# A change to a kernel

A Trainium2 kernel in Tile for eight cores. Each change is traced through the code before it is run; then its result is given, and at the end why.

## The inputs

From the reference program:

~~~python
kernel_name = 'mk_seq_preln_d1_jaxref_r2_aa6592'
_drawn_inputs = setup_float32
def setup_float32(seed: int=0):
    np.random.seed(seed)
    _w = jnp.asarray
    def _L0_attn_setup():
        import jax, jax.numpy as jnp
        import numpy as np
        BATCH, SEQ, D_MODEL = (4, 1024, 512)
        D_STATE, D_CONV = (16, 4)
        def _silu(u):
            return u * jax.nn.sigmoid(u)
        key = jax.random.key(0)
        ks = jax.random.split(key, 6)
        s = 0.02
        x = jax.random.normal(ks[0], (BATCH, SEQ, D_MODEL), jnp.float32)
        in_proj_w = jax.random.normal(ks[1], (2 * D_MODEL, D_MODEL), jnp.float32) * s
        conv_w = jax.random.normal(ks[2], (D_MODEL, D_CONV), jnp.float32) * s
        conv_b = jax.random.normal(ks[3], (D_MODEL,), jnp.float32) * s
        x_proj_w = jax.random.normal(ks[4], (2 * D_STATE + 1, D_MODEL), jnp.float32) * s
        A_log = jnp.log(jnp.broadcast_to(jnp.arange(1, D_STATE + 1, dtype=jnp.float32), (D_MODEL, D_STATE)))
        D_param = jnp.ones((D_MODEL,), jnp.float32)
        out_proj_w = jax.random.normal(ks[5], (D_MODEL, D_MODEL), jnp.float32) * s
        return {'x': x, 'in_proj_w': in_proj_w, 'conv_w': conv_w, 'conv_b': conv_b, 'x_proj_w': x_proj_w, 'A_log': A_log, 'D_param': D_param, 'out_proj_w': out_proj_w}
    _L0_attn_in = _L0_attn_setup()
    def _L0_ffn_setup():
        import jax, jax.numpy as jnp
        import numpy as np
        TOP_K = 2
        EPS = 1e-10
        key = jax.random.key(0)
        k1, k2, k3, k4 = jax.random.split(key, 4)
        B, S, H, E = (4, 1024, 512, 8)
        tokens = jax.random.normal(k1, (B, S, H), dtype=jnp.float32)
        router_w = jax.random.normal(k2, (E, H), dtype=jnp.float32) * (1.0 / np.sqrt(H))
        router_b = jax.random.normal(k3, (E,), dtype=jnp.float32) * 0.01
        expert_weights = jax.random.normal(k4, (E, H, H), dtype=jnp.float32) * (1.0 / np.sqrt(H))
        return {'tokens': tokens, 'router_w': router_w, 'router_b': router_b, 'expert_weights': expert_weights}
    _L0_ffn_in = _L0_ffn_setup()
    _d = {'L0_attn_x': _L0_attn_in['x'], 'L0_attn_in_proj_w': _L0_attn_in['in_proj_w'], 'L0_attn_conv_w': _L0_attn_in['conv_w'], 'L0_attn_conv_b': _L0_attn_in['conv_b'], 'L0_attn_x_proj_w': _L0_attn_in['x_proj_w'], 'L0_attn_A_log': _L0_attn_in['A_log'], 'L0_attn_D_param': _L0_attn_in['D_param'], 'L0_attn_out_proj_w': _L0_attn_in['out_proj_w'], 'L0_ffn_router_w': _L0_ffn_in['router_w'], 'L0_ffn_router_b': _L0_ffn_in['router_b'], 'L0_ffn_expert_weights': _L0_ffn_in['expert_weights']}
    _x0 = _d['L0_attn_x']
    _d['L0_attn_x'] = jax.random.normal(jax.random.fold_in(jax.random.key(0), 1), (8, 1024, 512), dtype=_x0.dtype)
    del _x0
    return _d
def setup_float32(seed=0):
    import zlib
    import numpy as np
    out = dict(_drawn_inputs(seed))
    spreads = {'L0_attn_D_param': (1.0, 0.6)}
    factors = {'L0_attn_in_proj_w': 2.886,
     'L0_attn_conv_w': 3.533,
     'L0_attn_conv_b': 3.38,
     'L0_attn_x_proj_w': 8.0,
     'L0_attn_A_log': 8.0,
     'L0_attn_out_proj_w': 2.727}
    for name, (base, spread) in spreads.items():
        noise = np.random.default_rng([zlib.crc32(name.encode()), seed]).standard_normal(out[name].shape)
        drawn = base * np.exp(spread * noise) if base else spread * noise
        out[name] = jnp.asarray(drawn.astype(out[name].dtype))
    for name, factor in factors.items():
        out[name] = (out[name] * factor).astype(out[name].dtype)
    return out
def setup_inputs():
    return {k: jnp.asarray(v).astype(jnp.bfloat16) for k, v in setup_float32(0).items()}
~~~

## The kernel

This version passes the check below.

~~~python
from contextlib import ExitStack
from concourse import mybir, bass
import concourse.tile as tile
from concourse.libnrt import PhysicalAddress, logical_to_physical_core_id, get_dma_mask_from_physical
BF = mybir.dt.bfloat16
F32 = mybir.dt.float32
U32 = mybir.dt.uint32
ALU = mybir.AluOpType
AF = mybir.ActivationFunctionType
ET = mybir.EngineType
L, D, NS, NE, DT = 1024, 512, 16, 8, 4
CHUNKS = [384, 384, 256]
PIECES = [3, 3, 1, 1]
LA, LAG, NDBD, NH, STAG, HST, REST = 12, 8, 28, 5, 12, 18, 10
LM = max(CHUNKS)
LN_EPS = 1e-5
EPS = 1e-10
def input_shard_spec():
    return {"L0_attn_x": (("core_a", "core_b", "hbm"), None, None)}
def route(arm, r_src, r_dst):
    base = arm.logical - arm.logical % 8
    s = logical_to_physical_core_id(base + r_src, arm.node_id_4)
    d = logical_to_physical_core_id(base + r_dst, arm.node_id_4)
    pa = PhysicalAddress.from_phys(d, node_id=arm.node_id_4)
    return pa, get_dma_mask_from_physical(s, d)
class Streams:
    def __init__(self):
        self.items = []
    def add(self, gen, delay=1):
        self.items.append([gen, delay])
    def tick(self):
        for it in list(self.items):
            it[1] -= 1
            if it[1] <= 0:
                try:
                    it[1] = next(it[0]) or 1
                except StopIteration:
                    self.items.remove(it)
    def drain(self, n=2000):
        while self.items:
            self.tick()
            n -= 1
            assert n, "streams stuck"
class Banks:
    def __init__(self, pool):
        self.pool, self.tags, self.count, self.owner, self.turn = pool, ["mm"], {}, {}, 0
    def free(self):
        return any(self.count.get(t, 0) < 2 for t in self.tags)
    def take(self, shape, dtype=F32):
        self.turn += 1
        order = self.tags[self.turn % len(self.tags):] + self.tags[:self.turn % len(self.tags)]
        tag = min(order, key=lambda t: self.count.get(t, 0))
        self.count[tag] = self.count.get(tag, 0) + 1
        assert self.count[tag] <= 2
        tl = self.pool.tile(shape, dtype, name=tag, tag=tag, bufs=2)
        self.owner[id(tl)] = (tag, tl)
        return tl
    def drop(self, tl):
        tag, _ = self.owner.pop(id(tl))
        self.count[tag] -= 1
    @property
    def live(self):
        return sum(self.count.values())
def kernel(tc, ins, outs):
    nc = tc.nc
    V, A, P, T, S = nc.vector, nc.scalar, nc.gpsimd, nc.tensor, nc.sync
    x_in = ins["L0_attn_x"]
    out = outs[0]
    NCH = len(CHUNKS)
    NL = L // 128
    starts = [sum(CHUNKS[:i]) for i in range(NCH)]
    with (
        tc.sbuf_pool(name="const", bufs=1) as cp,
        tc.sbuf_pool(name="work", bufs=1) as wp,
        tc.psum_pool(name="psum", bufs=1) as pp,
        tc.tile_pool(name="dram", bufs=1, space=bass.MemoryType.DRAM) as dp,
    ):
        def w_tile(shape, dtype, name, bufs):
            return wp.tile(shape, dtype, name=name, tag=name, bufs=bufs)
        resp = [cp.tile([128, n, D], BF, name=f"x{i}") for i, n in enumerate(PIECES)]
        xt = res = [resp[i][:, j] for i, n in enumerate(PIECES) for j in range(n)]
        win = cp.tile([128, DT, 2 * D], BF, name="win")
        cw = cp.tile([128, DT, 4], BF, name="cw")
        cb = cp.tile([128, DT], BF, name="cb")
        alog = cp.tile([128, DT, NS], BF, name="alog")
        dpar = cp.tile([128, DT], BF, name="dpar")
        wxr = cp.tile([33, D], BF, name="wxr")
        wo = cp.tile([128, DT, D], BF, name="wo")
        rwr = cp.tile([NE, D], BF, name="rwr")
        rb = cp.tile([1, NE], BF, name="rb")
        wexp = cp.tile([128, NE, DT, D], BF, name="wexp")
        ident = cp.tile([128, 128], BF, name="ident")
        identf = cp.tile([128, 128], F32, name="identf")
        zero = cp.tile([128, 128], BF, name="zero")
        ones = cp.tile([128, 128], BF, name="ones")
        epst = cp.tile([128, 1], F32, name="epst")
        iota = cp.tile([128, 2, NE], F32, name="iota")
        carry = cp.tile([128, DT, NS], BF, name="carry")
        cbf = cp.tile([128, DT], F32, name="cbf")
        nega = cp.tile([128, DT, NS], F32, name="nega")
        cdiag = cp.tile([128, DT, 4, 128], BF, name="cdiag")
        ddiag = cp.tile([128, DT, 128], BF, name="ddiag")
        wx = cp.tile([128, DT, 33], BF, name="wx")
        rw = cp.tile([128, DT, NE], BF, name="rw")
        mhi = cp.tile([128, DT, NE], BF, name="mhi")
        mlo = cp.tile([128, DT, NE], BF, name="mlo")
        srep = cp.tile([128, NE], F32, name="srep")
        rbrep = cp.tile([128, NE], F32, name="rbrep")
        xrh = cp.tile([128, NL, NE], BF, name="xrh")
        xrl = cp.tile([128, NL, NE], BF, name="xrl")
        xs = cp.tile([128, DT, 4 + LM], BF, name="xs")
        banks = Banks(pp)
        bg = Streams()
        st = [dict() for _ in CHUNKS]
        live = {}
        daq = []
        wd = [NS * n for n in CHUNKS]
        zd = [None] + [dp.tile([128, wd[c] + 1], BF, name=f"zd{c}") for c in range(1, NCH)]
        x2live, kpos, moeq = [0], [0], [0]
        def load_x(t):
            S.dma_start(out=xt[t], in_=x_in[0, t * 128:(t + 1) * 128, :])
        def early_loads():
            for t in range(CHUNKS[0] // 128):
                load_x(t)
            S.dma_start_transpose(win[:, :, 0:D], ins["L0_attn_in_proj_w"][0:D, :])
            S.dma_start(out=wxr[:], in_=ins["L0_attn_x_proj_w"][:, :])
            S.dma_start(out=cw[:], in_=ins["L0_attn_conv_w"].rearrange("(t p) k -> p t k", p=128))
            with nc.allow_non_contiguous_dma(reason="small per-channel vectors"):
                S.dma_start(out=cb[:], in_=ins["L0_attn_conv_b"].rearrange("(t p) -> p t", p=128))
                S.dma_start(out=dpar[:], in_=ins["L0_attn_D_param"].rearrange("(t p) -> p t", p=128))
            S.dma_start(out=alog[:], in_=ins["L0_attn_A_log"].rearrange("(t p) n -> p t n", p=128))
            S.dma_start_transpose(win[:, :, D:2 * D], ins["L0_attn_in_proj_w"][D:2 * D, :])
            for t in range(CHUNKS[0] // 128, NL):
                load_x(t)
        lt = {}
        def late_loads():
            yield 10
            for c in range(1, NCH):
                with nc.allow_non_contiguous_dma(reason="one element a row"):
                    S.dma_start(out=zd[c][:, wd[c]:wd[c] + 1], in_=zero[:, 0:1])
                for q in range(4):
                    w = wd[c] // 4
                    S.dma_start(out=zd[c][:, q * w:(q + 1) * w].rearrange("p (j w) -> p j w", w=128),
                                in_=zero[:].unsqueeze(1).to_broadcast([128, w // 128, 128]))
                    yield 1
            S.dma_start(out=rwr[:], in_=ins["L0_ffn_router_w"][:, :])
            S.dma_start(out=rb[:], in_=ins["L0_ffn_router_b"].rearrange("(o e) -> o e", o=1))
            lt["won"] = w_tile([128, DT, D], BF, "xe", 3)
            S.dma_start(out=lt["won"][:], in_=ins["L0_attn_out_proj_w"].rearrange("(t p) d -> p t d", p=128))
            yield 2
            for h in range(2):
                lt["xT", h] = w_tile([128, DT, L // 2], BF, "xe", 3)
                S.dma_start_transpose(lt["xT", h][:], x_in[0, h * (L // 2):(h + 1) * (L // 2), :])
                yield 2
            S.dma_start_transpose(wo[:], ins["L0_attn_out_proj_w"][:, :])
            yield 2
            bg.add(setup_router(), 4)
            for e in range(NE):
                S.dma_start(out=wexp[:, e], in_=ins["L0_ffn_expert_weights"][e].rearrange("(t p) d -> p t d", p=128))
                yield 2
        def early_consts():
            A.preload_act_table_set("natural_log_exp_and_others")
            P.memset(ident[:], 0.0)
            P.affine_select(out=ident[:], in_=ident[:], compare_op=ALU.not_equal, fill=1.0, base=0,
                            pattern=[[-1, 128]], channel_multiplier=1)
            P.memset(epst[:], LN_EPS)
            P.memset(ones[:], 1.0)
            P.memset(zero[:], 0.0)
            P.memset(xs[:, :, 0:4], 0.0)
            for e in range(NE):
                P.memset(iota[:, :, e:e + 1], float(e))
            P.tensor_copy(identf[:], ident[:])
        def diag_consts():
            for dt in range(DT):
                P.affine_select(out=cdiag[:, dt], in_=cw[:, dt].unsqueeze(2).to_broadcast([128, 4, 128]),
                                compare_op=ALU.is_equal, fill=0.0, base=0, pattern=[[0, 4], [-1, 128]], channel_multiplier=1)
            P.affine_select(out=ddiag[:], in_=dpar[:].unsqueeze(2).to_broadcast([128, DT, 128]),
                            compare_op=ALU.is_equal, fill=0.0, base=0, pattern=[[0, DT], [-1, 128]], channel_multiplier=1)
        spare = []
        def spin(n):
            for _ in range(0 if kpos[0] == NK - 1 and moeq[0] < NL - CHUNKS[-1] // 128 else n):
                T.matmul(spare[-1], ident[:], ident[:], start=True, stop=True)
        def lag(n):
            yield n + min(4, (len(daq) + 1) // 2)
        def need_bank():
            while not banks.free():
                yield 1
        def setup_router():
            yield from need_bank()
            ps = banks.take([128, DT, NE], BF)
            for dt in range(DT):
                T.transpose(ps[:, dt], rwr[:, dt * 128:(dt + 1) * 128], ident[0:NE, 0:NE])
            yield 1
            A.copy(rw[:], ps[:])
            banks.drop(ps)
            yield 2
            yield from need_bank()
            ps = banks.take([128, DT + 2, NE])
            for dt in range(DT):
                for ot in range(DT):
                    T.matmul(ps[:, dt], lt["won"][:, ot, dt * 128:(dt + 1) * 128], rw[:, ot], start=ot == 0, stop=ot == DT - 1)
            for dt in range(DT):
                T.matmul(ps[:, DT], ones[:], rw[:, dt], start=dt == 0, stop=dt == DT - 1)
            T.matmul(ps[:, DT + 1], ones[0:1, :], rb[:], start=True, stop=True)
            yield 2
            A.copy(mhi[:], ps[:, 0:DT])
            A.copy(srep[:], ps[:, DT])
            A.copy(rbrep[:], ps[:, DT + 1])
            yield 4
            V.tensor_tensor(mlo[:], ps[:, 0:DT], mhi[:], ALU.subtract)
            banks.drop(ps)
            yield 1
            yield from need_bank()
            ps = banks.take([128, NL, NE])
            for t in range(NL):
                h, o = divmod(t, NL // 2)
                for dt in range(DT):
                    T.matmul(ps[:, t], lt["xT", h][:, dt, o * 128:(o + 1) * 128], rw[:, dt], start=dt == 0, stop=dt == DT - 1)
                if t % 2:
                    yield 1
            yield 1
            A.copy(xrh[:], ps[:])
            yield 12
            V.tensor_tensor(xrl[:], ps[:], xrh[:], ALU.subtract)
            banks.drop(ps)
        def head(c):
            first = c == 0
            Lc, l0 = CHUNKS[c], starts[c]
            NT = Lc // 128
            s = st[c]
            mv = w_tile([128, NT, 2], F32, "mv", 2)
            r = w_tile([128, NT], F32, "rstd", 2)
            for t in range(NT):
                bs = w_tile([128, 6], F32, "bs", 4)
                V.bn_stats(bs[:], xt[l0 // 128 + t])
                V.bn_aggr(mv[:, t], bs[:])
                yield 1
            yield 1
            while live.get("hold"):
                yield 1
            A.activation(r[:], mv[:, :, 1], AF.Ln, bias=epst[:])
            A.activation(r[:], r[:], AF.Exp, scale=-0.5)
            if first:
                A.preload_act_table_set("silu_and_others")
            yield from lag(1)
            xnT = w_tile([128, DT, Lc], BF, "xnT", 2)
            tps, xns = {}, {}
            for t in range(NT + 2):
                if t < NT:
                    xns[t] = w_tile([128, D], BF, "xn", 3)
                    V.tensor_scalar(xns[t][:], xt[l0 // 128 + t], mv[:, t, 0:1], r[:, t:t + 1], ALU.subtract, ALU.mult)
                if not first:
                    if t < NT:
                        S.dma_start_transpose(xnT[:, :, t * 128:(t + 1) * 128], xns[t][:])
                    else:
                        yield 1
                    yield 1
                    continue
                if 1 <= t <= NT:
                    yield from need_bank()
                    if first:
                        spin(9)
                    tps[t - 1] = banks.take([128, DT, 128], BF)
                    for dt in range(DT):
                        T.transpose(tps[t - 1][:, dt], xns[t - 1][:, dt * 128:(dt + 1) * 128], ident[:])
                if t >= 2:
                    (V.tensor_copy if first and t % 2 else A.copy)(xnT[:, :, (t - 2) * 128:(t - 1) * 128], tps[t - 2][:])
                    banks.drop(tps[t - 2])
                yield 1
            if first:
                V.tensor_copy(cbf[:], cb[:])
                ps = banks.take([128, DT, 64], BF)
                for dt in range(DT):
                    T.transpose(ps[:, dt, 0:33], wxr[:, dt * 128:(dt + 1) * 128], ident[0:33, 0:33])
                V.tensor_copy(wx[:], ps[:, :, 0:33])
                banks.drop(ps)
            else:
                Lp = CHUNKS[c - 1]
            while live.get("convdone", -1) < c - 1:
                yield 1
            if not first:
                V.tensor_copy(xs[:, :, 0:4], xs[:, :, Lp:Lp + 4])
            pend = None
            def evac():
                et, ps = pend
                (V.tensor_copy if first and et % 2 else A.copy)(xs[:, et, 4:4 + Lc], ps[:])
                banks.drop(ps)
            def proj(off):
                yield from need_bank()
                ps = banks.take([128, Lc])
                for dt in range(DT):
                    T.matmul(ps[:], win[:, dt, off:off + 128], xnT[:, dt], start=dt == 0, stop=dt == DT - 1)
                    if dt == 1 and not first:
                        yield 1
                return ps
            for et in range(DT):
                ps = yield from proj(et * 128)
                if pend:
                    evac()
                pend = (et, ps)
                yield 1
            evac()
            yield 1
            xc = s["xc"] = w_tile([128, DT, Lc], BF, "xc", 3)
            zs = s["zs"] = w_tile([128, DT, Lc], BF, "zs", 3)
            def conv(et):
                yield from need_bank()
                ps = banks.take([128, Lc])
                for k in range(4):
                    T.matmul(ps[:], cdiag[:, et, k], xs[:, et, 1 + k:1 + k + Lc], start=k == 0, stop=k == 3)
                A.activation(xc[:, et], ps[:], AF.Silu, bias=cbf[:, et:et + 1])
                banks.drop(ps)
            def zproj(et):
                yield from need_bank()
                ps = banks.take([128, Lc])
                for dt in range(DT):
                    T.matmul(ps[:], win[:, dt, D + et * 128:D + (et + 1) * 128], xnT[:, dt], start=dt == 0, stop=dt == DT - 1)
                if first:
                    V.tensor_copy(zs[:, et], ps[:])
                else:
                    A.activation(zs[:, et], ps[:], AF.Silu)
                banks.drop(ps)
            def silus(fs):
                while live.get("hold") or len(daq) > 1 or kpos[0] < live.get("rest", 0):
                    yield 1
                live["hold"] = True
                A.preload_act_table_set("silu_and_others")
                if c == 1:
                    z0 = st[0]["zs"]
                    A.activation(z0[:], z0[:], AF.Silu)
                    live["z0"] = True
                for f in fs:
                    if f is zproj:
                        live["convdone"] = c
                    for et in range(DT):
                        yield from f(et)
                        yield 1 + et % 2
                A.preload_act_table_set("natural_log_exp_and_others")
                live["hold"] = False
                live["rest"] = kpos[0] + REST
            if first:
                for et in range(DT):
                    yield from conv(et)
                A.preload_act_table_set("natural_log_exp_and_others")
                for et in range(DT):
                    yield from zproj(et)
                live["convdone"] = 0
            else:
                yield from silus([conv, zproj])
            if not first:
                xcT = s["xcT"] = w_tile([128, NT, D], BF, "xcT", 3)
                for dt in range(DT):
                    S.dma_start_transpose(xcT[:, :, dt * 128:(dt + 1) * 128], xc[:, dt])
            yield 1
            yield from need_bank()
            pr = banks.take([128, NT, 33])
            for t in range(NT):
                for dt in range(DT):
                    T.matmul(pr[:, t], xc[:, dt, t * 128:(t + 1) * 128], wx[:, dt], start=dt == 0, stop=dt == DT - 1)
            yield 1
            sq, sa = w_tile([128, NT, 1], F32, "sq", 2), w_tile([128, NT, 1], F32, "sa", 2)
            A.activation(sa[:], pr[:, :, 32:33], AF.Abs)
            A.activation(sa[:], sa[:], AF.Exp, scale=-1.0)
            A.activation(sa[:], sa[:], AF.Ln, bias=1.0)
            yield from lag(1)
            yield from need_bank()
            pc = banks.take([NS, Lc])
            for dt in range(DT):
                T.matmul(pc[:], wx[:, dt, NS:2 * NS], xc[:, dt], start=dt == 0, stop=dt == DT - 1)
            yield 1
            V.scalar_tensor_tensor(sq[:], pr[:, :, 32:33], 0.0, sa[:], ALU.max, ALU.add)
            dB = s["dB"] = w_tile([128, NS, NT], BF, "dB", 3)
            V.tensor_tensor(dB[:].rearrange("p n t -> p t n"), pr[:, :, 0:NS], sq[:].to_broadcast([128, NT, NS]), ALU.mult)
            banks.drop(pr)
            ct = w_tile([NS, Lc], BF, "ct", 1)
            A.copy(ct[:], pc[:])
            banks.drop(pc)
            cd = dp.tile([NS, Lc], BF, name=f"cd{c}")
            S.dma_start(out=cd[:], in_=ct[:])
            s["cd"], s["crep"] = cd, []
            bg.add(dbd_stream(c))
            bg.add(crep_stream(c))
            if first:
                bg.tick()
            yield 1
            yield from need_bank()
            dr = banks.take([128, Lc])
            for t in range(NT):
                T.matmul(dr[:, t * 128:(t + 1) * 128], sq[:, t].to_broadcast([128, 128]), identf[:], start=True, stop=True)
            if first:
                xcT = s["xcT"] = w_tile([128, NT, D], BF, "xcT", 3)
            s["yg"] = w_tile([128, DT, Lc], BF, "yg", 2)
            def xtr(t):
                ps = banks.take([128, DT, 128], BF)
                for dt in range(DT):
                    T.transpose(ps[:, dt], xc[:, dt, t * 128:(t + 1) * 128], ident[:])
                return ps
            def xcp(t, ps):
                (V.tensor_copy if first else A.copy)(xcT[:, t], ps[:].rearrange("p a b -> p (a b)"))
                banks.drop(ps)
            if first:
                A.activation(nega[:], alog[:], AF.Exp)
                V.tensor_scalar(nega[:], nega[:], -1.0, None, ALU.mult)
            yield 1
            o = 0 if first else 1
            dl = s["dl"] = w_tile([128, o + Lc], F32, "dl", 3)
            if o:
                A.mul(dl[:, 0:1], epst[:], 0.0)
            A.copy(dl[:, o:o + Lc], dr[:])
            banks.drop(dr)
            yield 1
            if first:
                for t in range(NT):
                    yield from need_bank()
                    ps = xtr(t)
                    yield 1
                    xcp(t, ps)
            s["ready"] = True
        def crep_stream(c):
            s = st[c]
            for n in range(0, NS, 2):
                while c and live.get("crepfree", 0) <= c * 8 + n // 2 - 9:
                    yield 1
                cr = w_tile([128, 2, CHUNKS[c]], BF, "crep", 9)
                for j in range(2):
                    S.dma_start(out=cr[:, j], in_=s["cd"][n + j:n + j + 1, :].to_broadcast([128, CHUNKS[c]]))
                s["crep"].append(cr)
                if c:
                    yield 1
            if c == 0:
                bg.add(late_loads())
        def dbd_stream(c):
            s = st[c]
            s["dbd"] = {}
            NT = CHUNKS[c] // 128
            if c:
                with nc.allow_non_contiguous_dma(reason="diagonal elements"):
                    S.dma_start(out=zd[c][:, 0:wd[c]].rearrange("p (j w) -> p j w", w=128)[:, :, 0],
                                in_=s["dB"][:].rearrange("p n t -> p (n t)"))
                view = zd[c][:].flatten()[0:128 * wd[c]].rearrange("(p w) -> p w", w=wd[c])
            for n in range(NS):
                while c * NS + n - NDBD >= live.get("dbdfree", 0):
                    yield 1
                db = w_tile([128, NT, 128], BF, "dbd", NDBD)
                if c:
                    S.dma_start(out=db[:].rearrange("p t w -> p (t w)"), in_=view[:, n * NT * 128:(n + 1) * NT * 128])
                else:
                    P.affine_select(out=db[:], in_=s["dB"][:, n, :].unsqueeze(2).to_broadcast([128, NT, 128]),
                                    compare_op=ALU.is_equal, fill=0.0, base=0,
                                    pattern=[[0, NT], [-1, 128]], channel_multiplier=1)
                s["dbd"][n] = db
                if n >= 5 or c:
                    left = 64 * c - kpos[0] - 6
                    yield max(1, min(4, left // (NS - n))) if c else 1
        KEYS = [(c, dt, n) for c in range(NCH) for dt in range(DT) for n in range(NS)]
        NK = len(KEYS)
        def bgen(k):
            if k >= NK:
                return
            c, dt, n = KEYS[k]
            s, Lc = st[c], CHUNKS[c]
            while n not in s["dbd"]:
                bg.tick()
            b = live["b", k] = pp.tile([128, 512], F32, name="b", tag="b", bufs=2)
            o = 1 if c else 0
            if c:
                T.matmul(b[:, 0:1], ident[:], carry[:, dt, n:n + 1], start=True, stop=True)
            for t in range(Lc // 128):
                T.matmul(b[:, o + t * 128:o + (t + 1) * 128], s["xcT"][:, t, dt * 128:(dt + 1) * 128], s["dbd"][n][:, t], start=True, stop=True)
            if c == 0 and not banks.live:
                spare[0] = b[:, 384:512]
                spin(1)
            if dt == DT - 1:
                live["dbdfree"] = c * NS + n + 1
        def da_flush():
            for _ in range(2):
                if daq and not live.get("hold"):
                    da(daq.pop(0))
        def da(k):
            if k >= NK:
                return
            c, dt, n = KEYS[k]
            W = CHUNKS[c] + (c > 0)
            dA = live["dA", k] = w_tile([128, W], F32, "dA", LA + 2)
            A.activation(dA[:], st[c]["dl"][:, 0:W], AF.Exp, scale=nega[:, dt, n:n + 1])
        def scan(k):
            c, dt, n = KEYS[k]
            Lc = CHUNKS[c]
            if n % 2 == 0:
                live["h", k // 2] = live["hs", k // 2] = w_tile([128, 2, Lc + (c > 0)], BF, "h", NH)
            h = live["h", k // 2]
            W = Lc + (c > 0)
            V.tensor_tensor_scan(h[:, n % 2], live.pop(("dA", k))[:], live.pop(("b", k))[:, 0:W], 0.0, ALU.mult, ALU.add)
        def save(k):
            c, dt, n = KEYS[k]
            if n % 2 and c < NCH - 1:
                A.copy(carry[:, dt, n - 1:n + 1], live["hs", k // 2][:, :, CHUNKS[c] - (c == 0)])
            live.pop(("hs", k // 2), None)
        def hmul(k):
            c, dt, n = KEYS[k]
            hc = live["hc", k // 2] = w_tile([128, 2, CHUNKS[c]], BF, "hc", NH)
            E = V if k == NK - 1 else P
            E.tensor_tensor(hc[:], live.pop(("h", k // 2))[:, :, (c > 0):], st[c]["crep"][n // 2][:], ALU.mult)
            if dt == DT - 1:
                live["crepfree"] = c * 8 + n // 2 + 1
        def ysum(k):
            if not 0 <= k < NK:
                return
            c, dt, n = KEYS[k]
            if n == 0:
                live["y", c, dt] = pp.tile([128, CHUNKS[c]], F32, name="y", tag="y", bufs=2)
                T.matmul(live["y", c, dt][:], ddiag[:, dt], st[c]["xc"][:, dt], start=True, stop=False)
            y = live["y", c, dt]
            T.matmul(y[:], ident[:], live["hc", k // 2][:, n % 2], start=False, stop=n == NS - 1)
            if n == NS - 1:
                live["gate"] = (c, dt)
        def gate():
            if "gate" in live:
                while not live.get("z0"):
                    bg.tick()
                    da_flush()
                c, dt = live.pop("gate")
                V.tensor_tensor(st[c]["yg"][:, dt], live.pop(("y", c, dt))[:], st[c]["zs"][:, dt], ALU.mult)
                if dt == DT - 1:
                    bg.add(post(c), 2)
        def chain(c, t, tail):
            s = st[c]
            gt = starts[c] // 128 + t
            ts = slice(t * 128, (t + 1) * 128)
            sm = lambda n, name, d=F32: w_tile([128, n], d, name, 3)
            while x2live[0] >= 2 and not tail:
                yield 1
            x2live[0] += 1
            xtag = "y" if tail else "x2"
            x2 = pp.tile([128, D], F32, name=xtag, tag=xtag, bufs=2)
            T.matmul(x2[:], ident[:], xt[gt], start=True, stop=False)
            for dt in range(DT):
                T.matmul(x2[:], s["yg"][:, dt, ts], wo[:, dt], start=False, stop=dt == DT - 1)
            yield 1
            yield from need_bank()
            lg = banks.take([128, NE])
            T.matmul(lg[:], ident[:], xrh[:, gt], start=True, stop=False)
            T.matmul(lg[:], ident[:], xrl[:, gt], start=False, stop=False)
            for dt in range(DT):
                T.matmul(lg[:], s["yg"][:, dt, ts], mhi[:, dt], start=False, stop=False)
                T.matmul(lg[:], s["yg"][:, dt, ts], mlo[:, dt], start=False, stop=dt == DT - 1)
            if tail:
                spin(16)
            yield 2
            bs, mv = w_tile([128, 6], F32, "bs2", 3), sm(2, "mv2")
            V.bn_stats(bs[:], x2[:])
            V.bn_aggr(mv[:], bs[:])
            yield 1
            while live.get("hold"):
                yield 1
            r, nmr, lt1, lgs = sm(1, "r2"), sm(1, "nmr"), sm(NE, "lt1"), sm(NE, "lgs")
            A.activation(r[:], mv[:, 1:2], AF.Ln, bias=epst[:])
            V.scalar_tensor_tensor(lt1[:], srep[:], mv[:, 0:1], lg[:], ALU.mult, ALU.subtract, reverse1=True)
            banks.drop(lg)
            A.activation(r[:], r[:], AF.Exp, scale=-0.5)
            yield from lag(1)
            V.scalar_tensor_tensor(nmr[:], mv[:, 0:1], -1.0, r[:], ALU.mult, ALU.mult)
            V.scalar_tensor_tensor(lgs[:], lt1[:], r[:], rbrep[:], ALU.mult, ALU.add)
            yield 1
            xn = w_tile([128, D], BF, "xn2", 2)
            A.activation(xn[:], x2[:], AF.Identity, bias=nmr[:], scale=r[:])
            m8, ix, negm = sm(8, "m8"), sm(8, "ix", U32), sm(1, "negm")
            V.max(m8[:], lgs[:])
            if tail:
                spin(12)
            yield from lag(1)
            A.mul(negm[:], m8[:, 0:1], -1.0)
            V.max_index(ix[:], m8[:], lgs[:])
            yield from need_bank()
            tp = banks.take([128, DT, 128], BF)
            for ht in range(DT):
                T.transpose(tp[:, ht], xn[:, ht * 128:(ht + 1) * 128], ident[:])
            while live.get("hold"):
                yield 1
            ex, sz, e2 = sm(NE, "ex"), sm(2, "sz"), sm(2, "e2")
            A.activation(ex[:], lgs[:], AF.Exp, bias=negm[:], accum_out=sz[:, 1:2])
            A.activation(e2[:], m8[:, 0:2], AF.Exp, bias=negm[:], accum_out=sz[:, 0:1])
            yield from lag(1)
            mk = w_tile([128, 2, NE], F32, "mk", 3)
            yield 1
            V.tensor_tensor(mk[:], iota[:], ix[:, 0:2].unsqueeze(2).to_broadcast([128, 2, NE]), ALU.is_equal)
            xnT = w_tile([128, DT, 128], BF, "xn2T", 2)
            A.copy(xnT[:], tp[:])
            banks.drop(tp)
            yield 1
            s_, Z = sz[:, 0:1], sz[:, 1:2]
            dm, g, cc, cf = sm(2, "dm"), sm(1, "g"), sm(2, "cc2"), sm(NE, "cf", BF)
            V.scalar_tensor_tensor(dm[:, 0:1], Z, EPS, s_, ALU.mult, ALU.add)
            V.scalar_tensor_tensor(dm[:, 1:2], dm[:, 0:1], EPS, s_, ALU.mult, ALU.max)
            yield 1
            V.reciprocal(dm[:], dm[:])
            if tail:
                spin(12)
            V.tensor_scalar(g[:], dm[:, 0:1], s_, EPS, ALU.mult, ALU.mult)
            V.tensor_scalar(cc[:], e2[:], dm[:, 1:2], None, ALU.mult)
            yield 1
            V.scalar_tensor_tensor(cc[:], cc[:], g[:], cc[:], ALU.mult, ALU.add)
            V.tensor_tensor(mk[:], mk[:], cc[:].unsqueeze(2).to_broadcast([128, 2, NE]), ALU.mult)
            yield 1
            V.tensor_tensor(cf[:], mk[:, 0], mk[:, 1], ALU.add)
            yield 1
            cr = w_tile([128, NE, 128], BF, "cr", 2)
            def crmm(hf):
                ps = banks.take([128, 4, 128])
                for j in range(4):
                    e = hf * 4 + j
                    T.matmul(ps[:, j], cf[:, e:e + 1].to_broadcast([128, 128]), ident[:], start=True, stop=True)
                return ps
            xes = []
            bg.add(moe(c, t, x2, xes, tail), 1)
            for hf in range(2):
                yield from need_bank()
                ps = crmm(hf)
                yield 1
                A.copy(cr[:, hf * 4:(hf + 1) * 4], ps[:])
                banks.drop(ps)
                yield from lag(1)
                while live.get("xe", 0) >= 3:
                    yield 1
                live["xe"] = live.get("xe", 0) + 1
                xe = w_tile([128, 4, DT, 128], BF, "xe", 3)
                V.tensor_tensor(xe[:], xnT[:].unsqueeze(1).to_broadcast([128, 4, DT, 128]),
                                cr[:, hf * 4:(hf + 1) * 4].unsqueeze(2).to_broadcast([128, 4, DT, 128]), ALU.mult)
                xes.append(xe)
        def moe(c, t, x2, xes, tail):
            gt = starts[c] // 128 + t
            step = 4 if tail else 2
            while moeq[0] != gt:
                yield 1
            for i0 in range(0, NE * DT, step):
                while i0 // (4 * DT) >= len(xes):
                    yield 1
                for i in range(i0, i0 + step):
                    e, ht = divmod(i, DT)
                    T.matmul(x2[:], xes[e // 4][:, e % 4, ht], wexp[:, e, ht], start=False,
                             stop=i == NE * DT - 1, skip_group_check=True)
                if (i0 + step) % (4 * DT) == 0:
                    live["xe"] -= 1
                yield 1
            moeq[0] += 1
            yield 1
            A.copy(res[gt], x2[:])
            x2live[0] -= 1
            i = next(i for i in range(len(PIECES)) if pstart[i] + PIECES[i] > gt)
            if gt == pstart[i] + PIECES[i] - 1:
                gather(i)
        def post(c):
            tail = c == NCH - 1
            banks.tags = ["mm"]
            while banks.count.get("x2", 0):
                yield 1
            if tail:
                spare.append(pp.tile([128, 128], F32, name="b", tag="b", bufs=2)[:])
            if tail:
                old, bg.items = bg.items, []
            for t in range(CHUNKS[c] // 128):
                bg.add(chain(c, t, tail), 1 + t * (1 if tail else STAG))
            if tail:
                bg.items = bg.items + old
            yield 1
        pstart = [sum(PIECES[:i]) for i in range(len(PIECES))]
        recv = [dp.tile([7, 128, n, D], BF, name=f"recv{i}") for i, n in enumerate(PIECES)]
        link = []
        def gather(i):
            cc = link[0]
            rows = slice(pstart[i] * 128, (pstart[i] + PIECES[i]) * 128)
            for arm in tc.SwitchCoreId([ET.Pool, ET.SP], n=128):
                rank = arm.logical % 8
                if rank:
                    pa, mask = route(arm, rank, 0)
                    cc.remote_dma(recv[i][rank - 1], resp[i][:], remote_sem=cc.sems[i],
                                  pid=pa.pnc, routing_id=pa.rid, dma_engine_mask=mask)
                else:
                    if i == 0:
                        cc.wait_entry_barrier(synchronizes=[])
                    S.dma_start(out=out[0, rows, :].rearrange("(t p) f -> p t f", p=128), in_=resp[i][:])
                    n = sum(bin(route(arm, r, 0)[1]).count("1") for r in range(1, 8))
                    cc.wait_inc(cc.sems[i], n, acquire=[recv[i][:]])
                    if PIECES[i] == 1:
                        S.dma_start(out=out[1:8, rows, :], in_=recv[i][:].rearrange("r p o f -> r p (o f)"))
                        continue
                    for r in range(7):
                        S.dma_start(out=out[r + 1, rows, :].rearrange("(t p) f -> p t f", p=128), in_=recv[i][r])
        with tc.manual_schedule(engines={ET.Activation, ET.DVE, ET.PE, ET.Pool, ET.SP}), ExitStack() as stack:
            early_loads()
            early_consts()
            spare.append(pp.tile([128, 128], F32, name="b", tag="b", bufs=2)[:])
            spin(44)
            diag_consts()
            banks.tags = ["mm", "x2", "y"]
            for _ in head(0):
                pass
            banks.tags = ["mm", "x2"]
            def zg():
                yield from st[0]["zgate"]()
                s0done.append(1)
            def start(c, gen):
                while c > 2 and KEYS[min(kpos[0], NK - 1)][0] < c - 2:
                    yield 1
                yield from gen
            for c in range(1, NCH):
                bg.add(start(c, head(c)), 2 + HST * (c - 1))
            bgen(0)
            for k in range(LA):
                da(k)
            for k in range(NK + LAG + 1):
                if k < NK:
                    c, dt, n = KEYS[k]
                    kpos[0] = k
                    if k == 108:
                        link.append(stack.enter_context(tc.collective(
                            replica_groups=[list(range(8))], shared_outs=[t[:] for t in recv], sems=len(PIECES))))
                    if k + LA < NK:
                        cl = KEYS[k + LA][0]
                        while not st[cl].get("ready"):
                            bg.tick()
                    bgen(k + 1)
                    daq.append(k + LA)
                    da_flush()
                    while ("dA", k) not in live:
                        bg.tick()
                        da_flush()
                    scan(k)
                    if k % 2 == 0 and k:
                        save(k - 1)
                    if n % 2 == 1:
                        hmul(k)
                ysum(k - LAG)
                if k % 16 != (NS - 1 + LAG) % 16 or k >= NK:
                    if (k % 16 == (NS + 1 + LAG) % 16 and k > 32) or k == 37 or k >= NK:
                        gate()
                if k < NK:
                    bg.tick()
            bg.drain()
~~~

## The check

Each version is built for the chip and then run in the instruction-level simulator with its race detector on. The run must end, and the outputs must be finite and agree with the reference within bounds. A version can fail by a data race, a semaphore race, a deadlock, NaN or inf, wrong values, a read of memory that it has not written, or a refusal by the build. The simulator fills memory that was never written with NaN and refuses most reads of bytes that still belong to an earlier tile. Tile gives a tile its slot at its first write; tiles of one tag take their slots in the order in which the code first writes them, while other ready work may be reordered; a deadlock over slots is found when the kernel is built. The race detector takes semaphore waits and drains, with what follows from them, as order. Queue order serves between TensorE's matmuls and transposes, except in the row-tile case below; on another engine it does not order a compute instruction's write after an earlier compute instruction's read, whatever the distance. It also counts as data races, when nothing orders them, two engines on one PSUM bank and 32-partition quadrant, reads included; two matmuls from different row tiles of one tiling mode into one bank and quadrant; and two Pool instructions in which different Q7 cores both read or both write the same 16 partitions, the cores being counted from each operand's start partition. A wait on an engine's compute instruction covers its earlier compute instructions. Most reads of SBUF or PSUM bytes last written under another tensor's name are refused, padding included.

## Change 1, to the kernel above

~~~diff
--- before.py
+++ after.py
@@ -11,7 +11,7 @@
 L, D, NS, NE, DT = 1024, 512, 16, 8, 4
 CHUNKS = [384, 384, 256]
 PIECES = [3, 3, 1, 1]
-LA, LAG, NDBD, NH, STAG, HST, REST = 12, 8, 28, 5, 12, 18, 10
+LA, LAG, NDBD, NH, STAG, HST, REST = 12, 5, 28, 5, 6, 18, 10
 LM = max(CHUNKS)
 LN_EPS = 1e-5
 EPS = 1e-10
@@ -513,16 +513,19 @@
             y = live["y", c, dt]
             T.matmul(y[:], ident[:], live["hc", k // 2][:, n % 2], start=False, stop=n == NS - 1)
             if n == NS - 1:
-                live["gate"] = (c, dt)
-        def gate():
-            if "gate" in live:
+                live.setdefault("gates", []).append((k + LAG, c, dt))
+        def gate(k):
+            if live.get("gates"):
+                due, c, dt = live["gates"][0]
+                if k < due + 2 and k < NK or k < 2 * NS + LAG - 1 and not live.get("z0"):
+                    return
                 while not live.get("z0"):
                     bg.tick()
                     da_flush()
-                c, dt = live.pop("gate")
+                live["gates"].pop(0)
                 V.tensor_tensor(st[c]["yg"][:, dt], live.pop(("y", c, dt))[:], st[c]["zs"][:, dt], ALU.mult)
                 if dt == DT - 1:
-                    bg.add(post(c), 2)
+                    bg.add(post(c), 1)
         def chain(c, t, tail):
             s = st[c]
             gt = starts[c] // 128 + t
@@ -536,7 +539,6 @@
             T.matmul(x2[:], ident[:], xt[gt], start=True, stop=False)
             for dt in range(DT):
                 T.matmul(x2[:], s["yg"][:, dt, ts], wo[:, dt], start=False, stop=dt == DT - 1)
-            yield 1
             yield from need_bank()
             lg = banks.take([128, NE])
             T.matmul(lg[:], ident[:], xrh[:, gt], start=True, stop=False)
@@ -592,16 +594,19 @@
             dm, g, cc, cf = sm(2, "dm"), sm(1, "g"), sm(2, "cc2"), sm(NE, "cf", BF)
             V.scalar_tensor_tensor(dm[:, 0:1], Z, EPS, s_, ALU.mult, ALU.add)
             V.scalar_tensor_tensor(dm[:, 1:2], dm[:, 0:1], EPS, s_, ALU.mult, ALU.max)
-            yield 1
+            if t:
+                yield 1
             V.reciprocal(dm[:], dm[:])
             if tail:
                 spin(12)
             V.tensor_scalar(g[:], dm[:, 0:1], s_, EPS, ALU.mult, ALU.mult)
             V.tensor_scalar(cc[:], e2[:], dm[:, 1:2], None, ALU.mult)
-            yield 1
+            if t:
+                yield 1
             V.scalar_tensor_tensor(cc[:], cc[:], g[:], cc[:], ALU.mult, ALU.add)
             V.tensor_tensor(mk[:], mk[:], cc[:].unsqueeze(2).to_broadcast([128, 2, NE]), ALU.mult)
-            yield 1
+            if t:
+                yield 1
             V.tensor_tensor(cf[:], mk[:, 0], mk[:, 1], ALU.add)
             yield 1
             cr = w_tile([128, NE, 128], BF, "cr", 2)
@@ -731,9 +736,7 @@
                     if n % 2 == 1:
                         hmul(k)
                 ysum(k - LAG)
-                if k % 16 != (NS - 1 + LAG) % 16 or k >= NK:
-                    if (k % 16 == (NS + 1 + LAG) % 16 and k > 32) or k == 37 or k >= NK:
-                        gate()
+                gate(k)
                 if k < NK:
                     bg.tick()
             bg.drain()
~~~

### Trace

1. Hunks in order.
   - Constants: `LAG` 8→5 (distance from `scan`/`hmul` to `ysum`), `STAG` 12→6 (spacing of chains). `NH`, `LA`, `REST` are unchanged.
   - `ysum`/`gate`: the single `live["gate"]` becomes a list of (due, c, dt). `gate(k)` pops at most one, at due+2 or later while `k < NK`, with a further delay for small k. Touches PSUM tag `y` (2 slots), `yg`, `zs`.
   - `post(c)` is added with delay 1, not 2.
   - `chain`: the yield between the x2 and lg matmuls goes. Tags `x2` and `mm`.
   - `chain`: three yields are skipped when t is 0.
   - Main loop: `gate(k)` is called every k. No new buffer, shape, operand or semaphore appears.

2. `y` slots: is a third `y` written before the first is released? For k_y=15, `ysum` runs at k=20, so due=20. y1 starts at k=21, y2 (k_y=32) at k=37. The early return holds only while `k < 2 * NS + LAG - 1`, which is k<36, and `z0` is missing. At k=36 the call pops y0 at the latest, ticking until `z0` if needed, so the multiply is emitted before y2's first matmul. For y1: due=36, popped at 38; y3 starts at 53. In the middle, k_y=63 gives due=68, popped at 70. The slot order holds.

3. The last gates. NK=192 and the loop's k goes to 197. k_y=175 has due 180 and pops at 182. k_y=191 is summed at k=196, where `k < NK` is false, so it pops at once and adds `post(2)`; `bg.drain()` follows. No gate is left over.

4. Is `zs[0]` read before its silu? `head(1)` begins at tick 2: 3+1 ticks of statistics, a lag, 7 ticks of transposes, 8 of projection, reaching `silus` near tick 24. There `A.activation(z0[:], z0[:], AF.Silu)` is written before `live["z0"] = True`. y0 pops after that: `not live.get("z0")` returns for k<36, and the later path loops. That loop cannot spin for ever on `len(daq) > 1`, since `da_flush()` shrinks the queue, and `rest` is still 0.

5. LAG=5 against `hc`. Pair m is multiplied at k=2m+1 after `scan(k)` and consumed by `ysum` at k=2m+5 and 2m+6, so `live["hc", m]` exists. With 5 slots, pair m+5 is written at k=2m+11, after its predecessor's readers are emitted. PE waits on Pool, Pool on DVE's scan, the scan on `b` and `dA`; all stand earlier in their queues. No cycle arises here.

6. Does an earlier `chain` read router data before it is written? `post(0)` now runs at the k=70 tick and its first chain at about k=71 (formerly about 75). `late_loads` first steps at tick 1, waits 10, takes 8 ticks for the zero fills, then issues `won` at 19, `xT` at 21 and 23, `wo` at 25, and adds the router at 27 with delay 4. `setup_router`: 31 transposes, 34 matmuls, 36 copies, 40 `mlo`, 41–44 xr matmuls, 46 `xrh`, then `yield 12` and `xrl` near 58. Four banks are available, so waits are short. `xrl`, `mhi`, `srep` precede the first chain by about a dozen ticks; `wexp` is all issued by about tick 41.

7. Hold-and-wait over banks: `chain` keeps `lg` through `while live.get("hold")`, and `conv`/`zproj` need a bank while `hold` is set. After `post(0)` only the two `mm` banks remain, so two chains holding `lg` under a hold would stop tracing. The second chain now takes `lg` at about 77, not 87. When does `head(2)` hold? Its delay of 20 puts it in the wait for `head(1)`'s hold (about 24–36). With `daq` near 12 its lag is 5, giving 41; 6 ticks of transposes 47; 8 of projection plus one, 56. `rest` is about 45 and `daq` has shrunk by one per k to at most 1 by about 47. Eight silu steps at 1 or 2 ticks take 12, ending near 68. That is before the first chain and about 9 ticks before both banks could be caught. Even an overrun to 76 leaves one `mm` bank, as `conv` takes and drops in one step.

8. After the hold, `head(2)` keeps `pr` while asking for `pc`. Chains never ask for a second bank while holding one: `lg` is dropped before `tp`, `tp` before `crmm`. So `pc` is granted. `post(0)` also waits for `banks.count.get("x2", 0)` to reach zero before a chain uses that tag.

9. STAG=6 and `xe`: the cap `live.get("xe", 0) >= 3` matches three slots, and `moe` lowers it after the readers are written. If chain 1 takes two, chain 0 still gets one, its first half frees one, and the second follows. `x2live` admits two chains, so `xn2T` and `cr` with two slots suffice.

10. `gather(0)` needs `link[0]`, appended at k=108. Chain 0 from 71 reaches `moe` near 81 and finishes near 100; `moe` takes about 17 ticks a tile and is ordered by `moeq`. gt=2 ends near 135. The link exists by then.

11. Tail: tail chains skip the `x2live` test but increase it, so a chain of chunk 1 not yet admitted could wait on them for ever through `moeq`. `post(1)` runs at k=134; its first tile finishes near 165, admitting its third chain before k=192. The change moves this earlier, and the tail only to 196. The `y` tiles taken by the tail follow the final gates.

12. `yg` has two slots. Chunk 2's first write is the gate at k=150; chunk 0's last chain starts near 102, so its readers are already emitted. The skipped yields and the dropped one only move trace points: `mk`, `dm`, `cc`, `cf` keep their writer-before-reader order, with Tile's waits.

13. Weighing: no certain fault is found. The riskiest change is the earlier chain with closer stagger against the silu hold; `live["hold"] = False` is reached near tick 68, before `lg = banks.take([128, NE])` at 71 and 77. The tick counts carry some uncertainty from bank waits, but the margin covers several ticks. The forecast is a pass.

Verdict before the run: it passes the check (chance of passing: 85 in 100).

### Result

The version passed the check.

## Why change 1 passed

A near version read memory that it had not written, or went out of bounds:

~~~text
concourse.bass_interp.WorkerFailure: Worker process crashed during simulation: 1 (exit code 1), 2 (exit code 1), 3 (exit code 1), 4 (exit code 1), 5 (exit code 1), 6 (exit code 1), 7 (exit code 1), 8 (exit code 1)
Worker 1 raised RuntimeError: Attempt to read data for sbuf tensor yg_449 (id: 70) accessed memory that's uninitialized
(The other workers' errors are in this exception's `raised`, and on stderr.)
~~~

From that version to this one:

~~~diff
--- before.py
+++ after.py
@@ -514,11 +514,14 @@
             T.matmul(y[:], ident[:], live["hc", k // 2][:, n % 2], start=False, stop=n == NS - 1)
             if n == NS - 1:
-                live["gate"] = (c, dt)
-        def gate():
-            if "gate" in live:
+                live.setdefault("gates", []).append((k + LAG, c, dt))
+        def gate(k):
+            if live.get("gates"):
+                due, c, dt = live["gates"][0]
+                if k < due + 2 and k < NK or k < 2 * NS + LAG - 1 and not live.get("z0"):
+                    return
                 while not live.get("z0"):
                     bg.tick()
                     da_flush()
-                c, dt = live.pop("gate")
+                live["gates"].pop(0)
                 V.tensor_tensor(st[c]["yg"][:, dt], live.pop(("y", c, dt))[:], st[c]["zs"][:, dt], ALU.mult)
                 if dt == DT - 1:
@@ -734,7 +737,5 @@
                         hmul(k)
                 ysum(k - LAG)
-                if k % 16 != (NS - 1 + LAG) % 16 or k >= NK:
-                    if (k % 16 == (NS + 1 + LAG) % 16 and k > 32) or k == 37 or k >= NK:
-                        gate()
+                gate(k)
                 if k < NK:
                     bg.tick()
~~~

The place most likely to break is the bookkeeping of finished `y` sums. With `LAG` 5, `ysum` ends dt 0 of chunk 0 at k=20 and dt 1 at k=36.

In the near version each end assigned `live["gate"] = (c, dt)`, a single entry. Its call condition with `LAG` 5 skips k=22 because of `k > 32`, and skips k=36 because 36 % 16 is 4, equal to `(NS - 1 + LAG) % 16`. The first call is therefore at k=37, after (0, 1) has overwritten (0, 0). No multiply ever writes `yg[:, 0]` of chunk 0, and its chains then read `s["yg"][:, dt, ts]` for dt 0. That fits the message, uninitialized `yg_449`; the message names only the tile, so the reader is likely those matmuls.

In the kernel before the change, `LAG` 8 ended the sums at k=23 and 39, and `k == 37` emptied the entry between them.

Here `live.setdefault("gates", []).append(...)` keeps both entries, and `gate(k)` pops dt 0 by k=36, before the third `y` is first written at k=37. The last entry pops at k=196. The deciding rule, that bytes must be written before they are read, comes from the check and the message.

On a chip. No chip run of this version is shown, and a pass in the simulator leaves that open.

The trace in hindsight. The forecast was right. Steps 2 and 3 decided it: pops at k=36 at the latest, 38, 70, 182 and 196 recount correctly, so every `yg` slice is written. They asked about `y` slots and leftover entries, and did not name the overwrite that a single entry allows. Step 13 instead named the silu hold against the banks as riskiest.

Step 2's "The early return holds only while `k < 2 * NS + LAG - 1`" is false: `k < due + 2 and k < NK` also returns, which is why dt 1 pops at 38 and not 37.

Step 9's "`x2live` admits two chains" holds for non-tail chains; the tail skips that test, as step 11 says. Bank waits in steps 6 to 8 were estimates; the pass shows that they cause no stop in tracing.

To carry over. When a pipeline lag changes, recompute at which trips a one-entry hand-off is filled and emptied, and check that no second fill comes before the first is taken, since a lost entry leaves its output slice unwritten.
